# A change to a kernel

A Trainium2 kernel in raw Bass. Each change is traced through the code before it is run; then its result is given, and at the end why.

## The inputs

From the reference program:

~~~python
kernel_name = 'mk_xattn_ffn_d2_seqx_r4_f62a4c'
~~~

The reference program's inputs, by name, type and shape:

~~~text
x: float32 [8, 256, 256]
ctx_1024: float32 [8, 256, 256]
mask_BxSxS2_bf0: bool [8, 256, 256]
L0_xattn_Wq: float32 [256, 256]
L0_xattn_bq: float32 [256]
L0_xattn_Wk: float32 [256, 256]
L0_xattn_bk: float32 [256]
L0_xattn_Wv: float32 [256, 256]
L0_xattn_bv: float32 [256]
L0_xattn_Wo: float32 [256, 256]
L0_xattn_bo: float32 [256]
L0_xattn_rel_k_table: float32 [33, 16]
L0_xattn_rel_v_table: float32 [33, 16]
L0_ffn_W_router: float32 [256, 4]
L0_ffn_W1: float32 [4, 256, 1024]
L0_ffn_b1: float32 [4, 1024]
L0_ffn_Wo: float32 [1024, 256]
L0_ffn_bo: float32 [256]
L0_ffn_ln_gamma: float32 [256]
L0_ffn_ln_beta: float32 [256]
L1_xattn_Wq: float32 [256, 256]
L1_xattn_Wk: float32 [256, 256]
L1_xattn_Wv: float32 [256, 256]
L1_xattn_Wout: float32 [256, 256]
L1_xattn_b_out: float32 [256]
L1_ffn_weight: float32 [256, 256]
~~~

## The kernel

This version passes the check below. Parts that the changes do not touch are left out, as marked.

~~~python
from contextlib import ExitStack
import numpy as np
import concourse.bass as bass
from concourse import mybir
F32 = mybir.dt.float32
BF16 = mybir.dt.bfloat16
U8 = mybir.dt.uint8
ALU = mybir.AluOpType
ACT = mybir.ActivationFunctionType
AX = mybir.AxisListType
P = 128
B, S, D = 8, 256, 256
H = 16
DK = D // H
T = S // P
C = D // P
E, I = 4, 1024
IC = I // P
R = 16
NREL = 2 * R + 1
XLO = -(P + R)
XN = 2 * (P + R)
# ... lines 23 to 29 left out
STACK = len(QPART) * DK
PAIRS = 16
QPAIRS = PAIRS // T
SLOTS = PAIRS + T
INV_AFTER = QPAIRS + 3
INV_SLOT = [INV_AFTER + 1, SLOTS - 1]
# ... lines 36 to 57 left out
def attention_steps(thread):
    out = []
    for p in range(PAIRS):
        out.append(("S", p))
        if p == QPAIRS + 2 and thread == "A":
            out += [("W", p - 3)] + [("R", j) for j in range(4)] + [("T", p - 2)]
            continue
        out += [("T", p - 2)] if p >= 2 else []
        out += [("I", 0)] if p - 2 == INV_AFTER else []
# ... lines 67 to 114 stand in the diff
             Wr, W1, b1, Wf, bf, gamma, beta, Wq1, Wk1, Wv1, Wo1, bo1, Wb, out):
    with ExitStack() as stack:
        def sb(name, shape, dt=F32):
            return stack.enter_context(nc.sbuf_tensor(name, shape, dt))
        def dram(name, shape, dt=F32):
            return nc.dram_tensor(name, shape, dt, kind="Internal").ap()
# ... lines 121 to 130 left out
        rows = sb("rows", [P, 8, D])
        BV_D, BV_O0, BV_O1, BO0, BF_, GAMMA, BETA, BO1 = range(8)
        chb = sb("chb", [P, 6, C])
        relk_st = sb("relk_st", [STACK, 3, XN], BF16)
# ... lines 135 to 140 left out
        EC0 = 2 * R
# ... lines 142 to 144 left out
        CTT = sb("CTT", [P, C, S])
        XT = sb("XT", [P, C, S])
        XO = sb("XO", [P, T, D])
        QS = sb("QS", [STACK, H, S], BF16)
# ... lines 149 to 170 left out
        wt_mem = sb("wt_mem", [P, 4096])
# ... lines 172 to 183 left out
        mx = sb("mx", [P, 2 * PAIRS])
# ... lines 185 to 189 left out
        ohT = sb("ohT", [3 * E, S], BF16)
        hold = sb("hold", [P, 1])
        am = sb("am", [P, 3, T])
        wsum = sb("wsum", [P, 2])
        def split_room(mem, at):
# ... lines 195 to 201 stand in the diff
        def bank(n):
            return PS[:, n, :]
        def halves(n, a=C):
            return bank(n).rearrange("p (c s) -> p c s", c=a)
        scr = {"A": dict(q=dram("q_scr", (3, C, P, S), BF16), k=[dram(f"k_scr{v}", (3, C, P, S), BF16) for v in range(T)]),
               "B": dict(q=dram("qb_scr", (3, C, P, S), BF16), k=[dram("kb_scr", (3, C, P, S), BF16)])}
        rv_scr = dram("rv_scr", (T, H, DK, P))
        relv_small = dram("relv_small", (3, NREL, DK))
        relv_pad = dram("relv_pad", (3, XN, DK))
        sems = {("A", n): new_sem("a_" + n) for n in PER_A}
        sems.update({("B", n): new_sem("b_" + n) for n in PER_B})
        PER = {k: (PER_A if k[0] == "A" else PER_B)[k[1]] for k in sems}
        SHIFT = {"A": 0, "P": 1, "B": -1, "a": -1, "b": -2}
# ... lines 215 to 217 left out
        big_loaded, sync_passed = new_sem("big_loaded"), new_sem("sync_passed")
# ... lines 219 to 223 left out
        def sig(ins, thread, name, by=1):
            ins.then_inc(sems[sem_of(thread, name)], by)
            raised[sem_of(thread, name)] += by
        def waiter(eng, it, off, carrier=None):
            def wait(thread, *names, n=None):
                for name in names:
                    key = sem_of(thread, name)
                    per = PER[key]
                    value = (off + SHIFT[thread] + (1 if key[0] == "B" else 0)) * per + (per if n is None else n)
                    assert n is None or 0 < n <= per, (key, n)
                    if isinstance(it, int):
                        if 0 <= it + off + SHIFT[thread] < B:
                            eng.wait_ge(sems[key], it * per + value)
                    else:
                        assert value > 0, (key, value)
                        eng.wait_ge(sems[key], it * per + value)
                        if carrier is not None:
# ... lines 241 to 254 stand in the diff
        rkpad = et_mem[0:DK, 2048:2048 + 3 * XN].rearrange("p (a b) -> p a b", a=3)
        rkres = et_mem[0:DK, 2048 + 3 * XN:2048 + 6 * XN].rearrange("p (a b) -> p a b", a=3)
        rkP = [KS[0:DK, :, :, :].rearrange("p t h s -> p (t h s)")[:, i * 3 * XN:(i + 1) * 3 * XN].rearrange("p (a b) -> p a b", a=3) for i in range(3)]
        rv3 = Z[0:NREL, 0, 0:3 * DK].rearrange("p (a d) -> p a d", a=3)
        rvb = Z[0:NREL, 1, 0:2 * DK].rearrange("p (a d) -> p a d", a=2)
        rvrow = OT[:, 0, 0:2 * DK].rearrange("p (a d) -> p a d", a=2)
        b1v = [et_mem[0:E, i * I:(i + 1) * I] for i in range(2)]
        b1bf = [QS[0:E, 4 * i:4 * i + 4, :].rearrange("p h s -> p (h s)") for i in range(3)]
# ... lines 263 to 275 left out
        def _(sp):
            for m, w in enumerate([Wq0, Wk0, Wv0, Wo0, Wq1, Wk1, Wv1, Wo1]):
                sp.dma_start(WST[:, m, :, :], w.rearrange("(o p) d -> p o d", p=P)).then_inc(w_loaded, 16)
            sp.dma_start(wb, Wb.rearrange("(o p) d -> p o d", p=P)).then_inc(w_loaded, 16)
            sp.wait_ge(rel_step, 1)
            for a in range(3):
                sp.dma_start(relv_small[a], rv3[:, a, :]).then_inc(rel_dma, 16)
            sp.wait_ge(rel_dma, 48)
            low, mid = -R - XLO + 1, NREL - 2
            for a in range(3):
                sp.dma_start(relv_pad[a, 0:low, :], relv_small[a, 0:1, :].broadcast_to([low, DK])).then_inc(rel_dma, 16)
                sp.dma_start(relv_pad[a, low:low + mid, :], relv_small[a, 1:1 + mid, :]).then_inc(rel_dma, 16)
                sp.dma_start(relv_pad[a, low + mid:XN, :], relv_small[a, NREL - 1:NREL, :].broadcast_to([XN - low - mid, DK])).then_inc(rel_dma, 16)
            sp.wait_ge(rel_dma, 48 + 144)
            def toeplitz(a, first, n):
                return bass.AP(relv_pad.tensor, (a * XN + first) * DK, [[DK, P], [1, n * DK]])
            sp.dma_start(relv_d[:, :, :].rearrange("p s d -> p (s d)"), toeplitz(0, -(P - 1) - XLO, P + 1)).then_inc(relv_tab, 16)
            sp.dma_start(relv_o[:, 0, :, :].rearrange("p s d -> p (s d)"), toeplitz(1, 1 - XLO, R + 1)).then_inc(relv_tab, 16)
            sp.dma_start(relv_o[:, 1, :, :].rearrange("p s d -> p (s d)"), toeplitz(2, -(P + R - 1) - XLO, R + 1)).then_inc(relv_tab, 16)
            sp.wait_ge(relk_done, 1)
            for j, part in enumerate(KPART):
                sp.dma_start(relk_st[j * DK:(j + 1) * DK, :, :], rkP[part]).then_inc(relv_tab, 16)
# ... lines 298 to 308 stand in the diff
                    wait(thread, "part2", "part3", n=o + 1)
                    if o < 2 or thread == "B":
                        wait({"P": "A", "B": "b"}[thread], kind + "_stacked")
                    sig(sp.dma_start(dst.rearrange("i g p t -> p (i g) t"), room[2].rearrange("p i g t -> p (i g) t")), thread, done, 16)
# ... lines 313 to 319 stand in the diff
                        wait("A", "base")
                        sig(sp.dma_start(X[:, :, :], tiles(batch_of(x, "P"))), "P", "x_loaded", 16)
                    elif (thread, step) == ("P", "part3"):
                        kind, v = [("q", 0), ("k", 0), ("k", 1)][n]
                        write("P", kind, room_a[n], scr["A"]["k"][v] if kind == "k" else scr["A"]["q"], n, ("q_written", "k0_written", "k1_written")[n])
                    elif (thread, step) == ("P", "k_stack"):
                        for v in range(T):
                            wait("P", f"k{v}_written")
# ... lines 328 to 333 stand in the diff
                        wait("A", "relv_sbuf", n=qt + 1)
                        if qt == 0:
                            wait("a", "relv_loaded")
                        for j in range(4):
                            sig(sp.dma_start(rv_scr[qt].rearrange("h d q -> d h q")[:, :, j * 2 * R:(j + 1) * 2 * R],
                                             RV[2 * R * j:2 * R * j + DK, :, :]), "A", "relv_written", 16)
                    elif (thread, step) == ("A", "relv_load"):
                        wait("A", "relv_written")
                        wait("B", "xT_psum")
                        for qt in range(T):
                            sig(sp.dma_start(RVC[:, :, qt * P:(qt + 1) * P], rv_scr[qt].rearrange("(g h) d q -> (h d) g q", g=C)), "A", "relv_loaded", 16)
                    elif (thread, step) == ("B", "mask") and n == 0:
                        wait("b", "mask_scaled")
                        sig(sp.dma_start(MK[:, :, :], tiles(batch_of(mask, "B"))), "B", "mask_loaded", 16)
                    elif (thread, step) == ("B", "part3"):
                        write("B", "kq"[n], room_b[n], scr["B"]["k"][0] if n == 0 else scr["B"]["q"], n, "kq"[n] + "_written")
                    elif (thread, step) == ("B", "l1_stack"):
# ... lines 351 to 353 left out
                        else:
                            wait("B", "q_written")
# ... lines 356 to 358 left out
                        sig(sp.dma_start(tiles(batch_of(out, "B")), FB[:, :, :]), "B", "stored", 16)
            iterations(sp, body)
            sp.wait_ge(sems["B", "stored"], (1 + B) * 16)
        @block.gpsimd
        def _(pool):
# ... lines 364 to 382 left out
            pool.wait_ge(const_made, CONSTS)
            for n, times in PER_B.items():
# ... lines 385 to 392 stand in the diff
                    sig(G.tensor_tensor(m["rs"][:, :], m["ve"][:, :], halfs[:, :], ALU.pow), thread, "rstd")
                def carry():
# ... lines 395 to 401 stand in the diff
                        power("B", 1)
                    elif (thread, step) == ("A", "scale"):
                        wait("A", "relv_loaded", "wT_sbuf")
                        sig(G.tensor_tensor(RVC.rearrange("p g (t q) -> p g t q", t=T), RVC.rearrange("p g (t q) -> p g t q", t=T),
                                            RT[:, :, :, :].rearrange("p t g q -> p g t q"), ALU.mult), "A", "relv_scaled")
                    elif (thread, step) == ("P", "base"):
                        wait("P", "x_loaded")
                        wait("A", "x1_ready")
                        sig(add_row(XO, X, BO0), "P", "base")
                    elif (thread, step) == ("A", "copy"):
                        wait("B", "k_psum", "v_psum")
                        wait("A", "ctxT_sbuf")
                        carry()
                        sig(G.tensor_copy(CTB[:, :, :], CTT[:, :, :]), "A", "ctx_copied")
                    elif (thread, step) == ("B", "ffn_xT"):
                        wait("B", "xn_ready", n=1)
                        wait("b", "stored")
                        sig(add_row(FB, XNB, BF_), "B", "ffn_base")
                    elif (thread, step) == ("B", "ffn_end"):
                        wait("B", "x2_ready")
                        sig(add_row(FB, Z, BO1), "B", "base")
                    elif (thread, step) == ("B", "mask") and n == 1:
                        wait("B", "mask_loaded")
                        wait("b", "masked")
                        carry()
                        sig(G.tensor_scalar(MA[:, :, :], MK[:, :, :], MASKED, None, ALU.mult), "B", "mask_scaled")
                        wait("B", "mask_scaled")
                        carry()
                        for t in range(T):
                            sig(G.affine_select(out=MA[:, t, :], in_=MA[:, t, :], compare_op=ALU.is_ge, fill=MASKED,
                                                base=t * P, pattern=[[-1, S]], channel_multiplier=1), "B", "mask_ready")
            iterations(pool, body)
        @block.scalar
        def _(act):
# ... lines 436 to 438 left out
            for a, r in enumerate([0, NREL - 1]):
                act.dma_start(rvb[:, a, :], relv[r].partition_broadcast(NREL)).then_inc(aux_loaded, 16)
                act.dma_start(rvrow[:, a, :], relv[r].partition_broadcast(P)).then_inc(aux_loaded, 16)
                act.dma_start(chb[:, 2 + a, 0:1], bass.AP(relk.tensor, r * DK, [[0, P // DK], [1, DK], [1, 1]])).then_inc(aux_loaded, 16)
            act.dma_start(b1v[0], b1).then_inc(aux_loaded, 16)
            for a, b_ in enumerate([bq0, bk0]):
                act.dma_start(chb[:, a, :], b_.rearrange("(g p) -> p g", p=P), allow_slow_non_contiguous=True).then_inc(aux_loaded, 16)
            for row, src in [(BV_D, bv0), (BO0, bo0), (BF_, bf), (GAMMA, gamma), (BETA, beta), (BO1, bo1)]:
                act.dma_start(rows[:, row, :], src.partition_broadcast(P)).then_inc(aux_loaded, 16)
            act.dma_start(wr[:, :, :], Wr.rearrange("(c p) e -> p c e", p=P)).then_inc(aux_loaded, 16)
            for m in range(8):
# ... lines 450 to 458 stand in the diff
                        wait(thread, "f32_ready", n=o + 1)
                        sig(A.activation(part[:, 0, :, :], full, ACT.Copy), thread, "part1")
                    else:
                        wait(thread, "resid", n=o + 1)
                        sig(A.activation(part[:, 1, :, :], resid, ACT.Copy), thread, "part2")
                def exponentials(thread, p):
                    m = small[thread]
                    qt = p // QPAIRS
                    nk = S if thread == "A" or qt else P
# ... lines 468 to 473 left out
                    elif p == 0:
                        wait(other, "wT_psum")
                        wait("b", "rinv")
                    for i in range(2):
                        h = 2 * p + i
                        src = bank(p % 2)[:, i * S:i * S + nk] if thread == "A" else SM[:, p % 2, i, 0:nk]
# ... lines 480 to 486 stand in the diff
                        sig(A.activation(CTT[:, :, :], halves(6), ACT.Copy), "P", "ctxT_sbuf")
                    elif (thread, step) == ("P", "xT"):
                        wait("P", "xT_psum")
                        wait("A", "q_psum")
# ... lines 491 to 524 stand in the diff
                        qt = n // 4
                        wait("A", "relv_psum", n=qt + 1)
                        if qt == 0:
# ... lines 528 to 530 left out
                        sig(A.activation(RV[:, :, :], bank(RVB).rearrange("p (q h) -> p h q", h=H), ACT.Copy), "A", "relv_sbuf")
                    elif (thread, step) == ("B", "ffn_xT"):
# ... lines 533 to 544 left out
                    elif (thread, step) == ("B", "l1_f32"):
                        if n == 0:
                            wait("B", "k_psum", "ffn_psum")
# ... lines 548 to 554 left out
        def _(dve):
# ... lines 556 to 590 left out
            after(V.tensor_scalar(wscale[:, :], bank(4)[:, 0:1], 1.0 / (D * D), BIT_EPS, ALU.mult, ALU.add))
# ... lines 592 to 596 left out
            dve.wait_ge(abs_psum, 4)
            after(V.tensor_copy(wbT[:, :, :], bank(5)[:, 0:D].bitcast(BF16).rearrange("p (c d) -> p c d", c=C)))
# ... lines 599 to 607 stand in the diff
                        ins = V.bn_stats(m["st6"][:, t, :], src[:, t, :])
                    sig(ins, thread, "stats")
                    wait(thread, "stats", n=4 * n + 1)
# ... lines 611 to 613 left out
                    sig(ins, thread, "stats", 2)
                    wait(thread, "stats", n=4 * n + 3)
                    sig(V.tensor_scalar(m["ve"][:, :], m["mv"][:, :, 1], eps, None, ALU.add), thread, "stats")
                def normed(thread, n, src, dst):
# ... lines 618 to 622 left out
                def cut(thread, step, o):
                    full, resid, part = (room_a if thread == "P" else room_b)[o]
                    if step == "resid":
                        wait(thread, "part1", n=o + 1)
                        sig(V.tensor_tensor(resid, full, part[:, 0, :, :], ALU.subtract), thread, "resid")
                    else:
                        wait(thread, "part2", n=o + 1)
                        sig(V.tensor_tensor(part[:, 2, :, :], resid, part[:, 1, :, :], ALU.subtract), thread, "part3")
                def largest(thread, p):
                    nm = small[thread]["nm"]
                    wait(thread, "scores", n=p + 1)
# ... lines 634 to 653 left out
                    sig(V.tensor_scalar(nm[:, 2 * p:2 * p + 2], mx[:, 2 * p:2 * p + 2], -(DK ** -0.5), None, ALU.mult), "B", "negmax")
# ... lines 655 to 666 left out
                        sig(V.tensor_copy(WT_[:, 0:nk, 2 * hp:2 * hp + 2, :], src), "A", "wT_sbuf")
# ... lines 668 to 672 left out
                        sig(V.tensor_copy(WTB[:, p % 2, 0:nk, :, :], src), "B", "wT_sbuf")
                def inverse(thread, qt):
                    m = small[thread]
                    wait(thread, "exped", n=(qt + 1) * H)
# ... lines 677 to 681 left out
                    else:
                        wait(other, "wT_psum")
                    if thread == "A":
                        sig(V.reciprocal(rinv[:, :, :], m["sums"][:, qt, :].unsqueeze(2).broadcast_to([P, H, DK])), "A", "rinv")
                    else:
                        sig(V.reciprocal(m["sums"][:, qt, :], m["sums"][:, qt, :]), "B", "inverted")
                        wait("B", "inverted", n=qt + 1)
                        sig(V.scalar_tensor_tensor(out=rinv[:, :, :], in0=mx[:, qt * H:(qt + 1) * H].unsqueeze(2).broadcast_to([P, H, DK]), scalar=0.5 * MASKED,
                                                   in1=m["sums"][:, qt, :].unsqueeze(2).broadcast_to([P, H, DK]), op0=ALU.is_gt, op1=ALU.mult), "B", "rinv")
                    wait(thread, "wT_psum", n=INV_SLOT[qt] + 1)
                    sig(V.tensor_copy(RT[:, qt, :, :], bank(PW0 + INV_SLOT[qt] % 2)[:, 0:D].rearrange("p (g q) -> p g q", g=C)), thread, "wT_sbuf")
# ... lines 693 to 699 stand in the diff
                    elif (thread, step) == ("P", "normed"):
                        wait("P", "ctxT_psum")
                        normed("P", 0, X, CT)
                    elif (thread, step) == ("P", "v"):
                        wait("P", "v_psum")
                        wait("A", "pv_psum")
                        vp = bank(5).rearrange("p (k h a d) -> p k h a d", k=T, a=2, d=DK)
# ... lines 707 to 714 stand in the diff
                    elif step in ("resid", "part3"):
                        cut(thread, step, n)
                    elif step == "S" or step == "l1_S":
# ... lines 718 to 720 left out
                    elif step == "I" or step == "l1_I":
# ... lines 722 to 726 left out
                        sig(V.tensor_tensor(ot, po, rt, ALU.mult), "A", "unloaded")
                    elif (thread, step) == ("A", "finish"):
                        wait("A", "relv_scaled", "unloaded")
                        sig(V.tensor_tensor(OT[:, :, :], OT[:, :, :], RVC, ALU.add), "A", "oT")
# ... lines 731 to 733 left out
                        sig(V.tensor_tensor(Y[:, :, :], halves(RVB), XO[:, :, :], ALU.add), "A", "x1_ready")
# ... lines 735 to 746 left out
                        sig(V.tensor_reduce(lmax[:, :], lp, AX.X, ALU.max), "B", "route")
# ... lines 748 to 752 left out
                        sig(V.tensor_tensor(lg[:, :, :], lg[:, :, :], firsts[:, :, :], ALU.mult), "B", "route")
                        wait("B", "route", n=3)
                        sig(V.tensor_reduce(lmax[:, :], lg[:, :, :], AX.X, ALU.max), "B", "route")
# ... lines 756 to 760 left out
                    elif (thread, step) == ("B", "experts"):
                        if n == 0:
                            wait("B", "ohT_psum", n=1)
                            wait("b", "h_psum")
                            sig(V.tensor_copy(ohT[:, :], bank(6)[0:3 * E, 0:S // 2].bitcast(BF16)), "B", "ohT_sbuf")
                            wait("B", "xT_sbuf", n=1)
                            wait("b", "scores")
                        wait("B", "ohT_psum", n=2 + n)
                        for e in range(2):
                            sig(V.tensor_tensor(XE[:, 2 * n + e, :, :], XTB[:, :, :], bank(7 - n).rearrange("p (e s) -> p e s", e=2)[:, e:e + 1, :].broadcast_to([P, C, S]), ALU.mult), "B", "x_expert")
                    elif (thread, step) == ("B", "ffn_sum"):
                        wait("B", "ffn_psum", "ffn_base")
                        sig(V.tensor_tensor(XNB[:, :, :], halves(6), FB[:, :, :], ALU.add), "B", "ffn_sum")
                        wait("B", "ffn_sum")
# ... lines 775 to 778 left out
                        sig(V.tensor_tensor(XNB[:, :, :], XNB[:, :, :], rows[:, GAMMA:GAMMA + 1, :].broadcast_to([P, T, D]), ALU.mult), "B", "ffn_scale")
                        wait("B", "ffn_scale", n=1)
                        sig(V.tensor_tensor(XNB[:, :, :], XNB[:, :, :], rows[:, BETA:BETA + 1, :].broadcast_to([P, T, D]), ALU.add), "B", "ffn_scale")
                        wait("B", "ffn_scale", n=2)
                        sig(V.tensor_tensor(Z[:, :, :], Y[:, :, :], XNB[:, :, :], ALU.add), "B", "x2_ready")
# ... lines 784 to 790 left out
                            sig(V.tensor_copy(dst, vp[:, :, :, a, :]), "B", "v_sbuf")
                    elif (thread, step) == ("B", "l1_finish"):
                        wait("B", "weighed", "wT_sbuf")
                        wait(other, "y_psum")
                        sig(V.tensor_tensor(ot, po, rt, ALU.mult), "B", "oT")
                    elif (thread, step) == ("B", "l1_output"):
                        wait("B", "y_psum", "base")
                        sig(V.tensor_tensor(Z[:, :, :], halves(5), FB[:, :, :], ALU.add), "B", "x3_ready")
# ... lines 799 to 801 left out
                        sig(V.tensor_reduce(am[:, 0, :], XNB[:, :, :], AX.X, ALU.max, apply_absolute_value=True), "B", "amax")
                        wait("B", "amax", n=1)
                        sig(V.tensor_scalar(am[:, 0, :], am[:, 0, :], BIT_EPS, None, ALU.add), "B", "amax")
                        wait("B", "amax", n=2)
                        V.reciprocal(am[:, 1, :], am[:, 0, :])
                        sig(V.tensor_scalar(am[:, 2, :], am[:, 0, :], wscale[:, :], 1.0 / 127.0, ALU.mult, ALU.mult), "B", "amax")
# ... lines 808 to 812 left out
                        sig(V.tensor_scalar(XNB[:, :, :], XNB[:, :, :], 127.0, -128.0, ALU.min, ALU.max), "B", "zq")
                        wait("B", "zq", n=2)
                        sig(V.tensor_scalar(XNB[:, :, :], XNB[:, :, :], ROUND, None, ALU.add), "B", "zq")
                        wait("B", "zq", n=3)
                        sig(V.tensor_scalar(AQ, XNB[:, :, :], -ROUND, None, ALU.add), "B", "aq")
                    elif (thread, step) == ("B", "bit_T"):
                        wait("B", "aT_psum")
                        sig(V.tensor_copy(AQT, bank(5)[:, 0:D].bitcast(BF16).rearrange("p (c s) -> p c s", c=C)), "B", "aT_sbuf")
# ... lines 821 to 827 left out
        def _(pe):
            TE = nc.tensor
            pe.wait_ge(const_made, CONSTS)
            pe.wait_ge(w_loaded, 16 * 9)
            for m in range(8):
                if m >= 4:
                    pe.wait_ge(wtr_sbuf, m - 3)
                for c in range(C):
                    for o in range(C):
                        ins = TE.transpose(bank(m % 4)[:, c * D + o * P:c * D + (o + 1) * P], WST[:, m, o, c * P:(c + 1) * P], ident[:, :])
                ins.then_inc(wtr_psum, 1)
            pe.wait_ge(abs_psum, 1)
            TE.matmul(bank(4)[:, 0:1], ones, wsum[:, 0:1], start=True, stop=True).then_inc(abs_psum, 1)
            pe.wait_ge(abs_psum, 3)
            wbps = bank(5)[:, 0:D].bitcast(BF16)
            for c in range(C):
                for o in range(C):
# ... lines 845 to 853 stand in the diff
                            ins = TE.transpose(bank(dst_bank)[:, c * S + t * P:c * S + (t + 1) * P], src[:, t, c * P:(c + 1) * P], ident[:, :])
                    sig(ins, thread, name)
                def project_T(m, src, dst_bank, thread, name):
                    for g in range(C):
                        for c in range(C):
                            ins = TE.matmul(bank(dst_bank)[:, g * S:(g + 1) * S], wT[:, m, c, g * P:(g + 1) * P], src[:, c, :], start=c == 0, stop=c == C - 1)
                    sig(ins, thread, name)
# ... lines 861 to 865 left out
                def scores(thread, p):
# ... lines 867 to 872 left out
                    elif p == 0:
                        wait(thread, "q_stacked", "k_stacked")
                        if thread == "A":
                            wait("A", "rel_sbuf")
# ... lines 877 to 883 left out
                    for i in range(2):
# ... lines 885 to 891 left out
                        q0, k0 = (P - 2 * R, P) if qt == 0 else (0, P - R)
                        ins = TE.matmul(sv[q0:q0 + 2 * R, i, k0:k0 + R], EC[:, qt, h, :], ident[EC0:EC0 + R, EC0:EC0 + R], start=False, stop=True, skip_group_check=True)
                    sig(ins, thread, "scores")
                def probs_T(thread, p):
                    qt = p // QPAIRS
                    at = slot(p)
                    wait(thread, "exped", n=2 * (p + 1))
                    if at >= 2:
                        wait(thread, "wT_sbuf", n=at - 1)
# ... lines 901 to 903 left out
                    else:
                        wait(other, "wT_sbuf")
# ... lines 906 to 909 left out
                def weigh_values(thread, p):
# ... lines 911 to 922 left out
                    g, row = hp // 4, 32 * (hp % 4)
# ... lines 924 to 936 left out
                def relative_values(qt, j):
# ... lines 938 to 941 left out
                    for i in range(32):
# ... lines 943 to 947 left out
                        if seam:
                            s = (P - 1 if qt == 0 else R - 1) - q
                            ins = TE.matmul(ps, relv_o[:, qt, s:s + 2, :].rearrange("p s d -> p (s d)"), WT_[:, 1 - qt, :, q], start=False, stop=True, skip_group_check=True)
                    if j == 3:
                        sig(ins, "A", "relv_psum")
                def inverse_T(thread, qt):
                    at = INV_SLOT[qt]
                    wait(thread, "rinv", n=qt + 1)
                    wait(thread, "wT_sbuf", n=at - 1)
                    for g in range(C):
# ... lines 958 to 971 stand in the diff
                    elif (thread, step) == ("P", "xT"):
                        wait("P", "xn_ready", "ctxT_sbuf")
                        transpose_tiles(CT, 6, "P", "xT_psum")
                    elif (thread, step) == ("P", "q"):
                        wait("P", "xT_sbuf")
                        project_T(0, XT, 6, "P", "q_psum")
# ... lines 978 to 984 stand in the diff
                            wait("P", "rel_sbuf", n=n - 1)
# ... lines 986 to 992 stand in the diff
                        for t in range(T):
# ... lines 994 to 1000 stand in the diff
                    elif step == "T" or step == "l1_T":
                        probs_T(thread, n)
                    elif step == "W" or step == "l1_W":
                        weigh_values(thread, n)
                    elif step == "R":
                        relative_values(n // 4, n % 4)
                    elif step == "I" or step == "l1_I":
                        inverse_T(thread, n)
                    elif (thread, step) == ("A", "output"):
                        wait("A", "oT", "relv_sbuf")
                        project(3, OT, RVB, "A", "y_psum")
                    elif (thread, step) == ("B", "ffn_xT"):
                        wait("B", "xn_ready", n=1)
                        wait("b", "v_sbuf")
                        if with_a:
                            wait("A", "rel_sbuf")
                        transpose_tiles(XNB, 6, "B", "xT_psum")
# ... lines 1018 to 1036 left out
                    elif (thread, step) == ("B", "up"):
# ... lines 1038 to 1040 left out
                        elif n % 4 == 0 and n >= 8:
                            wait("B", "gelu", n=n // 4 - 1)
# ... lines 1043 to 1050 left out
                    elif (thread, step) == ("B", "down"):
                        wait("B", "gelu", n=max(3, n + 1))
# ... lines 1053 to 1057 left out
                    elif (thread, step) == ("B", "l1_k"):
                        wait("B", "gelu")
                        wait("a", "ctx_copied")
                        project_T(5, CTB, 7, "B", "k_psum")
                    elif (thread, step) == ("B", "l1_v"):
                        wait("B", "ffn_sum")
# ... lines 1064 to 1067 left out
                        transpose_tiles(XNB, 7, "B", "xT_psum")
# ... lines 1069 to 1098 left out
def kernel(**inputs):
# ... lines 1100 to 1103 left out
    for name in _INS:
        a = np.ascontiguousarray(inputs[name])
        arrays[f"in_{name}"] = a
        args.append(nc.dram_tensor(f"in_{name}", a.shape, mybir.dt.from_np(a.dtype), kind="ExternalInput").ap())
    args.append(nc.dram_tensor("out", (B, S, D), F32, kind="ExternalOutput").ap())
    _program(nc, *args)
    return run_bass_kernel_spmd(nc, [arrays], core_ids=[0]).results[0]["out"]
~~~

## The check

Each version is built for the chip and then run in the instruction-level simulator with its race detector on. The run must end, and the outputs must be finite and agree with the reference within bounds. A version can fail by a data race, a semaphore race, a deadlock, NaN or inf, wrong values, a read of memory that it has not written, or a refusal by the build. The simulator fills memory that was never written with NaN and refuses most reads of bytes that still belong to an earlier tile.

## Change 1, to the kernel above

~~~diff
--- before.py
+++ after.py
@@ -67,48 +67,45 @@
         out += [("W", p - 3)] if p >= 3 else []
     out += [("T", PAIRS - 2), ("W", PAIRS - 3), ("T", PAIRS - 1), ("W", PAIRS - 2), ("W", PAIRS - 1)]
     return out + ([("R", 4 + j) for j in range(4)] if thread == "A" else []) + [("I", 1)]
-FFN_START = {("S", 0): [("mask", 0), ("stats", 0), ("normed", 0)], ("S", 1): [("ffn_xT", 0)], ("S", 2): [("router", 0)],
-             ("T", 1): [("onehot_T", 0), ("experts", 0)], ("S", 4): [("experts", 1), ("mask", 1)]}
-BESIDE = [[("B", "up", n)] + ([("B", "gelu", n // 4 - 1)] if n % 4 == 0 and n else []) for n in range(2 * IC)]
+LAST = {("S", 0): [("stats", 3)], ("S", 1): [("normed", 3)], ("S", 2): [("quantise", 0)], ("S", 3): [("bit_T", 0)], ("T", 1): [("bit", 0)]}
+START = {("S", 0): [("mask", 0)], ("S", 2): [("stats", 0)], ("T", 0): [("normed", 0)], ("T", 1): [("ffn_xT", 0)]}
+HEAD = 7
+BESIDE = [[("B", "router", 0)], [("B", "onehot_T", 0), ("B", "experts", 0)], [("B", "experts", 1), ("B", "mask", 1)]]
+BESIDE += [[("B", "up", n)] + ([("B", "gelu", n // 4 - 1)] if n % 4 == 0 and n else []) for n in range(2 * IC)]
 BESIDE += [
     [("B", "down", 0), ("B", "gelu", 3)], [("B", "down", 1)], [("B", "down", 2)], [("B", "down", 3), ("B", "l1_k", 0)],
-    [("B", "ffn_sum", 0), ("B", "l1_v", 0)], [("B", "l1_f32", 0)], [("B", "ffn_end", 0), ("B", "part1", 0)], [("B", "resid", 0)],
-    [("B", "part2", 0), ("B", "stats", 2)], [("B", "part3", 0), ("B", "normed", 2)], [("A", "copy", 0)], [("B", "l1_stack", 0), ("B", "l1_xT", 0)],
-    [("P", "ctxT", 0), ("P", "stats", 0)], [("B", "l1_q", 0), ("P", "normed", 0)], [("B", "l1_f32", 1)], [("P", "xT", 0), ("B", "part1", 1)],
-    [("B", "resid", 1)], [("P", "q", 0), ("B", "part2", 1)], [("B", "part3", 1)], [("P", "f32", 0)], [("B", "l1_stack", 1), ("P", "k", 0)],
-    [("P", "part1", 0)], [("P", "resid", 0), ("P", "f32", 1)], [("P", "part2", 0)], [("P", "part1", 1), ("P", "part3", 0)], [("P", "resid", 1)],
-    [("P", "q_stack", 0), ("P", "part2", 1)], [("P", "part3", 1)]]
+    [("B", "ffn_sum", 0), ("B", "l1_v", 0)], [("B", "l1_f32", 0)], [("B", "ffn_end", 0), ("B", "part1", 0)], [("B", "resid", 0), ("A", "copy", 0)],
+    [("B", "part2", 0), ("B", "stats", 2)], [("P", "ctxT", 0), ("B", "part3", 0), ("B", "normed", 2)], [("P", "stats", 0)],
+    [("B", "l1_xT", 0), ("P", "normed", 0)], [("B", "l1_stack", 0)],
+    [("B", "l1_q", 0), ("P", "xT", 0)], [("B", "l1_f32", 1)], [("P", "q", 0), ("B", "part1", 1)], [("B", "resid", 1), ("P", "f32", 0)],
+    [("B", "part2", 1), ("P", "part1", 0)], [("P", "k", 0), ("P", "resid", 0), ("B", "part3", 1)], [("P", "part2", 0)], [("P", "part3", 0), ("B", "l1_stack", 1)],
+    [("P", "f32", 1)], [("P", "part1", 1)], [("P", "resid", 1), ("P", "q_stack", 0)], [("P", "part2", 1)], [("P", "part3", 1)]]
 LATER = [[("P", "part1", 2)], [("P", "resid", 2)], [("P", "part2", 2)], [("P", "part3", 2), ("P", "v", 0)], [("P", "k_stack", 0), ("P", "base", 0)]]
 RELATIVE = [("P", "rel", n) for n in range(9)]
-def order(with_a, with_b, with_prep):
-    there = {"A": with_a, "B": with_b, "P": with_prep}
-    out = [("P", "load", 0)]
-    groups, started, last = list(BESIDE), False, False
-    for step in attention_steps("A"):
+def order(k):
+    attention = attention_steps("A")
+    out, groups = [("P", "load", 0)], list(BESIDE)
+    for step in attention[HEAD:]:
         out.append(("A",) + step)
-        out += [("B",) + s for s in FFN_START.get(step, [])]
-        started = started or step == ("S", 4)
-        last = last or step == ("S", PAIRS - 1)
-        if started and groups and (last or groups[0] != [("P", "f32", 0)]):
+        if groups and (groups[0] != [("P", "f32", 1)] or attention.index(step) >= attention.index(("S", PAIRS - 1))):
             out += groups.pop(0)
     out += [s for group in groups for s in group]
     out += [("A", "unload", 0), ("A", "relv_load", 0), ("P", "f32", 2)] + RELATIVE[:2]
-    rest = LATER[:3] + [[s] for s in RELATIVE[2:5]] + LATER[3:] + [[s] for s in RELATIVE[5:]]
-    steps = [("B", "l1_" + s, n) for s, n in attention_steps("B")]
-    for step in steps:
-        out.append(step)
-        if step[1:] == ("l1_S", 2):
-            out.append(("A", "scale", 0))
-        elif step[1:] == ("l1_S", 4):
-            out.append(("A", "finish", 0))
-        elif step[1:] == ("l1_S", 5):
-            out.append(("A", "output", 0))
-        if step[1] == "l1_S" and step[2] > 0 and rest:
+    rest = LATER[:3] + [[s] for s in RELATIVE[2:4]] + LATER[3:] + [[s] for s in RELATIVE[4:6]]
+    for step in attention_steps("B"):
+        if step == ("I", 1):
+            out.append(RELATIVE[6])
+        out.append(("B", "l1_" + step[0], step[1]))
+        out += {("S", 2): [("A", "scale", 0)], ("S", 4): [("A", "finish", 0)], ("S", 5): [("A", "output", 0)]}.get(step, [])
+        if step[0] == "S" and step[1] > 0 and rest:
             out += rest.pop(0)
-    rest = [s for group in rest for s in group]
-    out += [("B", "l1_finish", 0), ("B", "l1_output", 0)]
-    out += [("B", s, n) for s, n in [("stats", 3), ("normed", 3), ("quantise", 0), ("bit_T", 0), ("bit", 0)]] + rest
-    return [s for s in out if there[s[0]]]
+    out += [RELATIVE[7], ("B", "l1_finish", 0), RELATIVE[8], ("B", "l1_output", 0)]
+    out = [(0,) + s for s in out]
+    for step in attention[:HEAD]:
+        out.append((1, "A") + step)
+        out += [(0, "B") + s for s in LAST.get(step, [])] + [(1, "B") + s for s in START.get(step, [])]
+    shift = {"A": 0, "P": 1, "B": -1}
+    return [s for s in out if 0 <= k + s[0] + shift[s[1]] < B]
 def slot(n_pair):
     return n_pair + (1 if n_pair > INV_AFTER else 0)
 def _program(nc, x, ctx_in, mask, Wq0, bq0, Wk0, bk0, Wv0, bv0, Wo0, bo0, relk, relv,
@@ -195,7 +192,7 @@
             return (mem[:, at:at + C * S].rearrange("p (c s) -> p c s", c=C), mem[:, at + C * S:at + 2 * C * S].rearrange("p (c s) -> p c s", c=C),
                     mem[:, at + 2 * C * S:at + 7 * C * S // 2].bitcast(BF16).rearrange("p (i c s) -> p i c s", i=3, c=C))
         et_mem = ET[:, :, :, :].rearrange("p t h q -> p (t h q)")
-        room_a = [split_room(et_mem, 0), split_room(et_mem, 7 * C * S // 2), split_room(wt_mem[:, :], 2048)]
+        room_a = [split_room(et_mem, 0), split_room(et_mem, H * P), split_room(wt_mem[:, :], 2048)]
         room_b = [split_room(q1_mem[:, :], 0)] * 2
         PS = stack.enter_context(nc.psum_tensor("PS", [P, 8, 512], F32))
         PW0, PO, RVB, FB0, FB1 = 2, 4, 5, 6, 7
@@ -241,14 +238,15 @@
                             eng.nop().then_inc(carrier, 1)
             return wait
         def iterations(eng, body, before_loop=None):
-            body(0, -1, order(False, False, True), False)
-            body(0, 0, order(True, False, True), True)
+            body(0, -1, order(-1))
+            body(0, 0, order(0))
             if before_loop:
                 before_loop()
             with eng.Fori(0, B - 2) as it:
-                body(it, 1, order(True, True, True), True)
-            body(0, B - 1, order(True, True, False), True)
-            body(0, B, order(False, True, False), False)
+                assert order(1) == order(B - 2)
+                body(it, 1, order(1))
+            body(0, B - 1, order(B - 1))
+            body(0, B, order(B))
         k1f = k1_mem[:, :]
         rk = k1f[0:DK, 0:NREL]
         rkd = k1f[0:DK, 64:64 + 3 * NREL].rearrange("p (a b) -> p a b", a=3)
@@ -298,11 +296,10 @@
             for i in range(3):
                 sp.dma_start(b1p[i * E:(i + 1) * E, :], b1bf[i]).then_inc(relv_tab, 16)
             sp.wait_ge(relv_tab, 16 * 12)
-            def body(it, off, steps, with_a):
-                wait = waiter(sp, it, off, sync_passed)
+            def body(it, first, steps):
                 def batch_of(t, thread):
-                    first = off + SHIFT[thread]
-                    return (t[first:B] if first else t)[bass.ds(it, 1)] if not isinstance(it, int) else t[first:first + 1]
+                    at = off + SHIFT[thread]
+                    return t[at:at + 1] if isinstance(it, int) else t[at:B][bass.ds(it, 1)]
                 def tiles(ap):
                     return ap.rearrange("o (t p) d -> p (o t) d", p=P)
                 def write(thread, kind, room, dst, o, done):
@@ -313,7 +310,9 @@
                 def stack_up(thread, kind, src, dst):
                     for j, part in enumerate(QPART if kind == "q" else KPART):
                         sig(sp.dma_start(dst[j * DK:(j + 1) * DK, :, :], src[part].rearrange("g (h d) t -> d (g h) t", d=DK)), thread, kind + "_stacked", 16)
-                for thread, step, n in steps:
+                for ahead, thread, step, n in steps:
+                    off = first + ahead
+                    wait = waiter(sp, it, off, sync_passed)
                     if (thread, step) == ("P", "load"):
                         wait("A", "xT_psum")
                         sig(sp.dma_start(CT[:, :, :], tiles(batch_of(ctx_in, "P"))), "P", "ctx_loaded", 16)
@@ -328,6 +327,7 @@
                             stack_up("P", "k", scr["A"]["k"][v], KS[:, v, :, :])
                     elif (thread, step) == ("P", "q_stack"):
                         wait("P", "q_written")
+                        wait("A", "scores")
                         stack_up("P", "q", scr["A"]["q"], QS[:, :, :])
                     elif (thread, step) == ("A", "R") and n % 4 == 3:
                         qt = n // 4
@@ -385,8 +385,7 @@
                 pool.nop().then_inc(sems["B", n], times)
             pool.nop().then_inc(batches_setup, 1)
             setup_over(pool)
-            def body(it, off, steps, with_a):
-                wait = waiter(pool, it, off)
+            def body(it, first, steps):
                 def power(thread, n):
                     m = small[thread]
                     wait(thread, "stats", n=4 * (n + 1))
@@ -395,7 +394,9 @@
                     G.tensor_tensor(hold[:, :], halfs[:, 0:1], halfs[:, 1:2], ALU.add)
                 def add_row(dst, src, row):
                     return G.tensor_tensor(dst[:, :, :], src[:, :, :], rows[:, row:row + 1, :].broadcast_to([P, T, D]), ALU.add)
-                for thread, step, n in steps:
+                for ahead, thread, step, n in steps:
+                    off = first + ahead
+                    wait = waiter(pool, it, off)
                     if step == "stats":
                         power(thread, n)
                     elif (thread, step) == ("B", "ffn_sum"):
@@ -450,9 +451,7 @@
                 act.wait_ge(wtr_psum, m + 1)
                 A.activation(wT[:, m, :, :], halves(m % 4), ACT.Copy).then_inc(wtr_sbuf, 1)
             setup_over(act)
-            def body(it, off, steps, with_a):
-                wait = waiter(act, it, off)
-                other = "A" if with_a else "b"
+            def body(it, first, steps):
                 def cut(thread, step, o):
                     full, resid, part = (room_a if thread == "P" else room_b)[o]
                     if step == "part1":
@@ -480,7 +479,11 @@
                         sig(A.activation(W[:, p % W_RING, i, 0:nk], src, ACT.Exp, bias=m["nm"][:, h:h + 1],
                                          scale=1.0 if thread == "A" else DK ** -0.5,
                                          accum_out=m["sums"][:, qt, h % H:h % H + 1]), thread, "exped")
-                for thread, step, n in steps:
+                for ahead, thread, step, n in steps:
+                    off = first + ahead
+                    wait = waiter(act, it, off)
+                    with_a = not isinstance(it, int) or 0 <= off < B
+                    other = "A" if with_a else "b"
                     if (thread, step) == ("P", "ctxT"):
                         wait("P", "ctxT_psum")
                         wait("A", "k_psum", "v_psum", "ctx_copied")
@@ -491,34 +494,37 @@
                         sig(A.activation(XT[:, :, :], halves(6), ACT.Copy), "P", "xT_sbuf")
                     elif (thread, step) == ("P", "f32") and n == 0:
                         wait("P", "q_psum")
-                        wait("A", "scores")
+                        wait("A", "scores", n=QPAIRS)
                         for g in range(C):
                             ins = A.activation(room_a[0][0][:, g, :], halves(6)[:, g, :], ACT.Identity, bias=chb[:, 0, g:g + 1])
                         sig(ins, "P", "f32_ready")
                     elif (thread, step) == ("P", "f32"):
                         v = n - 1
                         wait("P", "k_psum")
+                        wait("A", "scores")
                         if v == 1:
                             wait("A", "relv_psum", "pv_psum")
                         for g in range(C):
                             for kt in range(T):
                                 col = 1 if kt == v else (5 if kt > v else 4)
-                                ins = A.activation(room_a[n][0][:, g, kt * P:(kt + 1) * P], halves(6)[:, g, kt * P:(kt + 1) * P], ACT.Identity, bias=chb[:, col, g:g + 1])
+                                ins = A.activation(room_a[n][0][:, g, kt * P:(kt + 1) * P], halves(7)[:, g, kt * P:(kt + 1) * P], ACT.Identity, bias=chb[:, col, g:g + 1])
                         sig(ins, "P", "f32_ready")
                     elif step in ("part1", "part2"):
                         cut(thread, step, n)
                     elif (thread, step) == ("P", "rel"):
                         wait("P", "rel_psum", n=n + 1)
+                        if n % 4 == 0 and n < 8:
+                            wait("P", ("q_written", "k0_written")[n // 4])
                         if n == 0:
-                            wait("P", "q_written", "k0_written")
+                            wait("P", "part3", n=1)
                         if n < 8:
                             sig(A.activation(ET[:, n // 4, :, (n % 4) * 32:(n % 4 + 1) * 32],
-                                             bank(7 - n % 2).rearrange("p (q h) -> p h q", h=H), ACT.Copy), "P", "rel_sbuf")
+                                             bank(6 + n % 2).rearrange("p (q h) -> p h q", h=H), ACT.Copy), "P", "rel_sbuf")
                         else:
                             for t in range(T):
                                 at = R if t == 0 else 0
                                 sig(A.activation(EC[:, t, :, at:at + R],
-                                                 bank(7)[EC0:EC0 + R, t * 256:(t + 1) * 256].rearrange("p (q h) -> p h q", h=H), ACT.Copy), "P", "rel_sbuf")
+                                                 bank(6)[EC0:EC0 + R, t * 256:(t + 1) * 256].rearrange("p (q h) -> p h q", h=H), ACT.Copy), "P", "rel_sbuf")
                     elif (thread, step) == ("A", "S"):
                         exponentials("A", n)
                     elif (thread, step) == ("A", "R") and n % 4 == 3:
@@ -599,9 +605,7 @@
             dve.wait_ge(relv_tab, 16 * 12)
             dve.nop().then_inc(setup_dve, 1)
             setup_over(dve)
-            def body(it, off, steps, with_a):
-                wait = waiter(dve, it, off)
-                other = "A" if with_a else "b"
+            def body(it, first, steps):
                 def stats(thread, n, src, eps):
                     m = small[thread]
                     for t in range(T):
@@ -693,7 +697,11 @@
                 po = bank(PO).rearrange("p (t g q) -> p g t q", t=T, g=C)
                 ot = OT[:, :, :].rearrange("p g (t q) -> p g t q", t=T)
                 rt = RT[:, :, :, :].rearrange("p t g q -> p g t q")
-                for thread, step, n in steps:
+                for ahead, thread, step, n in steps:
+                    off = first + ahead
+                    wait = waiter(dve, it, off)
+                    with_a = not isinstance(it, int) or 0 <= off < B
+                    other = "A" if with_a else "b"
                     if (thread, step) == ("P", "stats"):
                         wait("P", "x_loaded")
                         stats("P", 0, X, LN_EPS)
@@ -707,8 +715,8 @@
                         for a in range(2):
                             for var in range(2):
                                 dst = V2[:, var, :, :, :].rearrange("p k (h a) d -> p k h a d", a=2)[:, :, :, a, a * DK:(a + 1) * DK]
-                                first, last = (BV_D, BV_D) if var == 0 else (BV_O0, BV_O1)
-                                row = rows[:, first:last + 1, :].rearrange("p k (h a d) -> p k h a d", a=2, d=DK)[:, :, :, a, :]
+                                low_row, high_row = (BV_D, BV_D) if var == 0 else (BV_O0, BV_O1)
+                                row = rows[:, low_row:high_row + 1, :].rearrange("p k (h a d) -> p k h a d", a=2, d=DK)[:, :, :, a, :]
                                 if var == 0:
                                     row = row.broadcast_to([P, T, H // 2, DK])
                                 sig(V.tensor_tensor(dst, vp[:, :, :, a, :], row, ALU.add), "P", "v_sbuf")
@@ -845,9 +853,7 @@
                     ins = TE.transpose(wbps[:, c * D + o * P:c * D + (o + 1) * P], wbbf[:, o, c * P:(c + 1) * P], ident_bf[:, :])
             ins.then_inc(abs_psum, 1)
             setup_over(pe)
-            def body(it, off, steps, with_a):
-                wait = waiter(pe, it, off)
-                other = "A" if with_a else "b"
+            def body(it, first, steps):
                 def transpose_tiles(src, dst_bank, thread, name):
                     for c in range(C):
                         for t in range(T):
@@ -958,14 +964,19 @@
                         hs = H // C
                         ins = TE.transpose(bank(PW0 + at % 2)[:, g * P:(g + 1) * P], rinv[:, g * hs:(g + 1) * hs, :].rearrange("p h d -> p (h d)"), ident[:, :])
                     sig(ins, thread, "wT_psum")
-                for thread, step, n in steps:
+                for ahead, thread, step, n in steps:
+                    off = first + ahead
+                    wait = waiter(pe, it, off)
+                    with_a = not isinstance(it, int) or 0 <= off < B
+                    other = "A" if with_a else "b"
                     if (thread, step) == ("P", "ctxT"):
                         wait("P", "ctx_loaded")
                         wait("B", "v_sbuf")
                         transpose_tiles(CT, 6, "P", "ctxT_psum")
                     elif (thread, step) == ("P", "k"):
-                        wait("P", "f32_ready", n=1)
-                        project_T(1, CTT, 6, "P", "k_psum")
+                        wait("P", "ctxT_sbuf")
+                        wait("B", "f32_ready")
+                        project_T(1, CTT, 7, "P", "k_psum")
                     elif (thread, step) == ("P", "v"):
                         wait("A", "x1_ready")
                         project(2, CTT, 5, "P", "v_psum")
@@ -978,7 +989,7 @@
                     elif (thread, step) == ("P", "rel") and n < 8:
                         if n == 0:
                             wait("P", "q_stacked")
-                            wait("B", "f32_ready")
+                            wait("P", "f32_ready", n=1)
                         elif n == 1:
                             wait("P", "f32_ready")
                         else:
@@ -986,7 +997,7 @@
                         qt, q0 = n // 4, (n % 4) * 32
                         for q in range(q0, q0 + 32):
                             lo = -q - XLO
-                            ins = TE.matmul(bank(7 - n % 2)[:, (q - q0) * H:(q - q0 + 1) * H], relk_st[:, 0, lo:lo + P], QS[:, :, qt * P + q], start=q == q0, stop=True, skip_group_check=True)
+                            ins = TE.matmul(bank(6 + n % 2)[:, (q - q0) * H:(q - q0 + 1) * H], relk_st[:, 0, lo:lo + P], QS[:, :, qt * P + q], start=q == q0, stop=True, skip_group_check=True)
                         sig(ins, "P", "rel_psum")
                     elif (thread, step) == ("P", "rel"):
                         wait("P", "rel_sbuf", n=7)
@@ -994,7 +1005,7 @@
                             for j in range(R):
                                 q = (P - R + j) if t == 0 else (P + j)
                                 lo = ((P if t == 0 else P - R) - q) - XLO
-                                ins = TE.matmul(bank(7)[EC0:EC0 + R, t * 256 + j * H:t * 256 + (j + 1) * H], relk_st[:, 1 + t, lo:lo + R], QS[:, :, q], start=t == 0 and j == 0, stop=True, skip_group_check=True)
+                                ins = TE.matmul(bank(6)[EC0:EC0 + R, t * 256 + j * H:t * 256 + (j + 1) * H], relk_st[:, 1 + t, lo:lo + R], QS[:, :, q], start=t == 0 and j == 0, stop=True, skip_group_check=True)
                         sig(ins, "P", "rel_psum")
                     elif step == "S" or step == "l1_S":
                         scores(thread, n)
~~~

### Trace

1. Hunks in diff order.
- Step lists: `FFN_START` gives way to `LAST`, `START` and `HEAD = 7`; `BESIDE` is regrouped; `order(k)` tags each step with `ahead`.
- `room_a[1]` moves from 1792 to `H * P` = 2048 inside `et_mem`.
- `iterations` calls `body(it, first, order(k))`.
- Each engine's body sets `off = first + ahead` and makes `wait` per step; `batch_of` is rewritten.
- SP: `q_stack` gains `wait("A", "scores")`.
- ACT: `f32` 0 waits for `scores` `n=QPAIRS`, `f32` 1 and 2 for all; k is read from bank 7; `rel` waits for `q_written` or `k0_written` by half; its banks are `6 + n % 2`, and bank 6 for n = 8.
- DVE: `first, last` becomes `low_row, high_row`.
- PE: P `k` writes bank 7 and waits for `ctxT_sbuf` and B `f32_ready`; `rel` 0 waits for `f32_ready` `n=1`.

2. Which steps exist? `attention_steps("A")` begins S0, S1, S2, T0, S3, T1, W0, which are the seven of `HEAD`. Every key of `LAST` and `START` is among them. With the filter `0 <= k + s[0] + shift < B`, k = -1 gives P batch 0 and A's head for batch 0. k = 0 gives A's rest for 0, P for 1, A's head for 1 and B's start for 0. k = 7 gives A's rest for 7, B's rest for 6 and B's start for 7; k = 8 gives B's rest for 7. Each batch gets every part once.

3. Does one loop body serve k = 1..6? At k = 1 the lowest B batch is 0; at k = 6 A's head is 7 and P is 7. No filter differs, so `assert order(1) == order(B - 2)` holds. `batch_of` for P: `at` = 1 + 1 = 2, `t[2:8]` with it 0..5, in range. For the mask load, `off` = 2, shift -1, `at` = 1, so `t[1:8]` with it 0..5 gives batches 1..6. Batch 0's mask is loaded at k = 0 and batch 7's at k = 7.

4. Are wait values right? Lowest case, "b" at `off` 1: (1 - 2 + 1) * per + per = per, positive. A head step at `off` 2 on an A semaphore asks, at it = 0, for 3 * per: batches 0, 1 and 2. P in the same body made batch 2. A's "b" waits name B batch `off - 2` = 0, whose layer-1 attention stands earlier in that body. `with_a` is false only for `off` -1 and 8, as the former argument was.

5. Could one semaphore mix two batches? In B, `stats` 3 and `normed` 3 (S0, S1) precede `stats` 0 (S2) and `normed` 0 (T0). So `stats`, `rstd` and `xn_ready` of the old batch are raised before those of the new one. `ffn_xT` of the new batch follows the old `l1_xT`; the FB rewrite has `wait("b", "stored")`, with the store issued in the `bit` group before it. A's head of the next batch comes after `output` of the current one.

6. `et_mem` has T * H * P = 4096 words. Room 0 covers 0..1791 and room 1 2048..3839, each inside one qt half of ET. May `f32` 0 write half 0 after only 8 scores? `scores` is raised once per pair; pairs 0..7 have qt = 0, and `n=QPAIRS` = 8 covers them. The ET matmul stands in lines left out; the printed neighbour indexes `EC[:, qt, h, :]`, which agrees with a per-qt split. Room 1 and room 2 follow the full `wait("A", "scores")`.

7. Are the rooms finished before `rel` overwrites ET? `rel` 0..3 write half 0 after `q_written` and `part3` `n=1`. `rel` 4..7 write half 1 after `k0_written`, whose DMA waited for `part2`, `part3` at n = 2. `rel` 8 writes EC on ACT, behind `f32` 1, which waited for all A scores. Every overwrite has a covering wait.

8. QS was formerly protected through `f32` 0, which waited for all scores. With that weakened, does `q_stack` overwrite a query still being read? The added `wait("A", "scores")` on SP closes it. KS is reached through `k0_written`, which follows `f32` 1.

9. Can that SP wait deadlock? `f32` 1 is held until S15. The steps S4 to S14 number 33 + 4 for R + 1 for I = 38, so S15 is the 39th. The groups before `f32` 1 number 3 + 16 + 4 + 17 = 40. `q_stack` comes after `f32` 1, hence after S15 on every engine. Relay R3 of SP (after S10) is also earlier. No later SP step feeds a score of this batch.

10. Bank 7. Layer-1 k and xT use it; the old `rel` 0 also waited for B `f32_ready` before writing it. P `k` now waits for B `f32_ready` in full, and `l1_f32` 1 precedes it in the list. ACT reads `halves(7)` for `f32` 1 and 2; `rel` 1 writes bank 7 after all three `f32_ready`. The exact bank of `l1_q` is left out.

11. Bank 6. ctxT waits for B `v_sbuf`; xT waits for `ctxT_sbuf`; q waits for `xT_sbuf`; `rel` 0 waits for `f32_ready` `n=1`. `rel` 2 into bank 6 needs `rel_sbuf` 1, and `n - 1` = 1. `rel` 8 reuses bank 6 from `rel` 6 and waits for 7. The ACT read of `rel` 8 is `bank(6)`, matching PE. The next writer, `ffn_xT`, waits for A `rel_sbuf`, at `off` = k + 1 the batch P just prepared. PSUM collisions (the Trainium skill's PSUM page: two engines on one bank and quadrant) are kept off by these waits.

12. Moves in `BESIDE`. `copy` writes CTB after `k_psum`, `v_psum`; ctxT on ACT waits for `ctx_copied`, and the copy precedes it. P `normed` waits for `ctxT_psum`, issued earlier on PE. P `v` is now popped at l1_S6; `output` stands at l1_S5, so `x1_ready` is raised before it. Pops: 3 + 2 + 2 + 2 = 9, and 15 S steps offer places; `rel` 6, 7 and 8 are placed explicitly before the head's S0.

13. New overlap: `normed` 0 writes XNB at T0, before `bit_T` reads AQ at S3. DVE writes AQ from XNB in `quantise`, one step earlier in its order. Where AQ and AQT live is left out, as are the bank and waits of `bit`. The printed lines show no conflict; this remains the weakest point.

14. Python scoping: nested helpers read `wait`, `off` and `other` when called, after the loop sets them. `first` on DVE is no longer overwritten, thanks to `low_row`, so `off` stays right. Operand forms are unchanged apart from bank numbers, the start of `room_a[1]` and the slices of `batch_of`.

15. No fault follows from the printed lines. The riskiest new access is the ACT write of `room_a[0]` into ET half 0 during the second half of the scores; `wait("A", "scores", n=QPAIRS)` closes it, with `q_stack`'s added wait beside it. The residual risk is a race through a left-out alias or bank of `bit`. A pass is forecast.

Verdict before the run: it passes the check (chance of passing: 71 in 100).

### Result

The version passed the check.

## Why change 1 passed

A near version deadlocked:

~~~text
DeadlockException: Deadlock detected!
simulate(): machine quiescent with 56 timeline(s) still parked — deadlock:
  core 0 I-127: parked on SemWait { wait: SyncWait { sync_type: semaphore, id: 135, ant_name: Some("a_relv_sbuf"), wait_mode: sem_ge_imm, wait_value: Some(1), wait_reg: None }, receive_overhead_ns: 0 }
  core 0 I-1590: parked on SemWait { wait: SyncWait { sync_type: semaphore, id: 127, ant_name: Some("a_scores"), wait_mode: sem_ge_imm, wait_value: Some(33), wait_reg: None }, receive_overhead_ns: 7 }
[cut]
~~~

From that version to this one:

~~~diff
--- before.py
+++ after.py
@@ -716,6 +716,6 @@
                             for var in range(2):
                                 dst = V2[:, var, :, :, :].rearrange("p k (h a) d -> p k h a d", a=2)[:, :, :, a, a * DK:(a + 1) * DK]
-                                first, last = (BV_D, BV_D) if var == 0 else (BV_O0, BV_O1)
-                                row = rows[:, first:last + 1, :].rearrange("p k (h a d) -> p k h a d", a=2, d=DK)[:, :, :, a, :]
+                                low_row, high_row = (BV_D, BV_D) if var == 0 else (BV_O0, BV_O1)
+                                row = rows[:, low_row:high_row + 1, :].rearrange("p k (h a d) -> p k h a d", a=2, d=DK)[:, :, :, a, :]
                                 if var == 0:
                                     row = row.broadcast_to([P, T, H // 2, DK])
~~~

It most easily breaks in Python scoping. Each engine body now computes `off = first + ahead` for every step, from its parameter `first`. The DVE step `("P", "v")` used to assign `first, last = (BV_D, BV_D) if var == 0 else (BV_O0, BV_O1)`. That was harmless while `off` was itself a parameter. Now it would rewrite the batch offset of all later DVE steps in that call. The line `low_row, high_row = ...` prevents this.

The near version lacks the rename. After the last trip (`var == 1`), `first` is `BV_O0`, which is 1. In `body(0, -1, order(-1))` the next-batch head follows `v`, so its `off` is 1 + 1 = 2 instead of 0. `largest("A", 0)` then runs `wait(thread, "scores", n=p + 1)` for 2 * 16 + 1 = 33, the printed `wait_value: Some(33)` on `a_scores`. The right value is 1. I-1590 is thus likely this DVE wait. Too few scores can be raised without DVE, so everything stops. I-127, waiting for `a_relv_sbuf` 1, is likely the SP wait in `R` of batch 0, a consequence.

In the loop `first` is already 1, so the clobber would change nothing there. The rule comes from the code (a Python assignment rebinds the parameter); the message confirms it.

On a chip. No chip run of this version is shown, and a pass in the simulator leaves that open.

The trace in hindsight. The forecast was right. Step 14 decided it: it names `low_row` as what keeps `first`, and so `off`, intact on DVE. Step 15 ranked the `room_a[0]` write as riskiest instead; no run tests that choice.

Step 9, "`f32` 1 is held until S15", is false. Its own counts, 38 steps before S15 and 40 earlier groups, put `f32` 1 at the 41st step, W12, after S15 and T13; the gate in `order` never delays it. The conclusion stands.

Steps 6, 10 and 13 rested partly on left-out lines: the ET matmul, the bank of `l1_q`, the place of AQ and the waits of `bit`. The pass settles these doubts for the simulator only.

To carry over. When a per-call offset becomes a value recomputed at each step from a parameter, search every engine's body for local assignments that reuse the parameter's name, and work out the wait values of the steps after them in the first and last calls, where the loop's own value cannot hide the error.
